# Gate arithmetic on the vector engine, the placement of one expert's scaling, and the order of gate transposes and early score products on the tensor engine

A Trainium2 kernel in raw Bass, reviewed for correctness before it was run.

## The reference

~~~python
import numpy as np
import jax
import jax.numpy as jnp
def _softmax(x, axis=-1):
    return jax.nn.softmax(x, axis=axis)
def _gelu(x):
    return jax.nn.gelu(x, approximate=True)
def _silu(x):
    return jax.nn.silu(x)
def _sigmoid(x):
    return jax.nn.sigmoid(x)
def _layernorm(x, axis=-1, eps=1e-05):
    m = jnp.mean(x, axis=axis, keepdims=True)
    v = jnp.var(x, axis=axis, keepdims=True)
    return (x - m) / jnp.sqrt(v + eps)
def _scatter_add(tgt, idx, src, axis=0):
    return tgt.at[idx].add(src)
def _segment_sum(src, seg, n):
    return jax.ops.segment_sum(src, seg, n)
kernel_name = 'mk_decoder_preln_d1_seqx_r8_98e815'
def setup_inputs(seed: int=0):
    np.random.seed(seed)
    _w = jnp.asarray
    def _rec_inputs():
        import jax
        import jax.numpy as jnp
        _rk = jax.random.key(seed)
        x = 7.22e-05 + 1 * jax.random.normal(jax.random.fold_in(_rk, 1), (32, 128, 128), jnp.float32)
        _lenS = 128 - jax.random.randint(jax.random.fold_in(_rk, 7), (32,), 0, max(1, 128 // 4) + 1, jnp.int32)
        _lenS2 = 128 - jax.random.randint(jax.random.fold_in(_rk, 8), (32,), 0, max(1, 128 // 4) + 1, jnp.int32)
        _ctx_1024P = jax.random.normal(jax.random.fold_in(_rk, 11), (32, 16, 128), jnp.float32)
        _ctx_1024c = jax.random.dirichlet(jax.random.fold_in(_rk, 511), 0.3 * jnp.ones((16,), jnp.float32), (32, 128))
        _ctx_1024t = jnp.einsum('bsk,bkd->bsd', _ctx_1024c, _ctx_1024P)
        _ctx_1024t = _ctx_1024t * jax.lax.rsqrt(jnp.mean(jnp.square(_ctx_1024t)) + 1e-12) * 0.953939
        ctx_1024 = 4.13588e-05 + 0.999923 * (_ctx_1024t + 0.3 * jax.random.normal(jax.random.fold_in(_rk, 611), (32, 128, 128), jnp.float32))
        return (x, ctx_1024)
    x, ctx_1024 = _rec_inputs()
    def _L0_attn_setup():
        import jax, jax.numpy as jnp
        import numpy as np
        OUT_DIM = 128
        key = jax.random.key(seed)
        k1, k2, k3, k4 = jax.random.split(key, 4)
        B, N, D = (4, 256, 128)
        s = 1.0 / np.sqrt(D)
        return {'x': jax.random.normal(k1, (B, N, D), dtype=jnp.float32), 'W_query': jax.random.normal(k2, (D, OUT_DIM), dtype=jnp.float32) * s, 'W_key': jax.random.normal(k3, (D, OUT_DIM), dtype=jnp.float32) * s, 'W_value': jax.random.normal(k4, (D, OUT_DIM), dtype=jnp.float32) * s}
    _L0_attn_all = _L0_attn_setup()
    _L0_attn_in = {k: v for k, v in _L0_attn_all.items() if k in ('W_query', 'W_key', 'W_value')}
    del _L0_attn_all
    def _L0_xattn_setup():
        import jax, jax.numpy as jnp
        import numpy as np
        D_MODEL = 128
        N_HEAD = 16
        D_HEAD = D_MODEL // N_HEAD
        NEG = -1000000000.0
        key = jax.random.key(seed)
        ks = jax.random.split(key, 11)
        B, T, C = (4, 256, D_MODEL)
        s = 1.0 / np.sqrt(C)
        return {'q': jax.random.normal(ks[0], (B, T, C), jnp.float32), 'k': jax.random.normal(ks[1], (B, T, C), jnp.float32), 'v': jax.random.normal(ks[2], (B, T, C), jnp.float32), 'w_q': jax.random.normal(ks[3], (C, C), jnp.float32) * s, 'b_q': jnp.zeros((C,), jnp.float32), 'w_k': jax.random.normal(ks[4], (C, C), jnp.float32) * s, 'b_k': jnp.zeros((C,), jnp.float32), 'w_v': jax.random.normal(ks[5], (C, C), jnp.float32) * s, 'b_v': jnp.zeros((C,), jnp.float32), 'w_o': jax.random.normal(ks[6], (C, C), jnp.float32) * s, 'b_o': jnp.zeros((C,), jnp.float32)}
    _L0_xattn_all = _L0_xattn_setup()
    _L0_xattn_in = {k: v for k, v in _L0_xattn_all.items() if k in ('w_q', 'b_q', 'w_k', 'b_k', 'w_v', 'b_v', 'w_o', 'b_o')}
    del _L0_xattn_all
    def _L0_ffn_setup():
        import jax, jax.numpy as jnp
        import numpy as np
        TEMPERATURE = 1.0
        TOPK = 2
        key = jax.random.key(seed)
        ks = jax.random.split(key, 6)
        S, B, H, F, E = (256, 4, 128, 512, 8)
        x = jax.random.normal(ks[0], (S, B, H), dtype=jnp.float32)
        gate_w = jax.random.normal(ks[1], (E, H), dtype=jnp.float32) * (1.0 / np.sqrt(H))
        w1 = jax.random.normal(ks[2], (E, H, F), dtype=jnp.float32) * (1.0 / np.sqrt(H))
        b1 = jnp.zeros((E, F), dtype=jnp.float32)
        w2 = jax.random.normal(ks[3], (E, F, H), dtype=jnp.float32) * (1.0 / np.sqrt(F))
        b2 = jnp.zeros((E, H), dtype=jnp.float32)
        return {'x': x, 'gate_w': gate_w, 'w1': w1, 'b1': b1, 'w2': w2, 'b2': b2}
    _L0_ffn_all = _L0_ffn_setup()
    _L0_ffn_in = {k: v for k, v in _L0_ffn_all.items() if k in ('gate_w', 'w1', 'b1', 'w2', 'b2')}
    del _L0_ffn_all
    return {'x': x, 'ctx_1024': ctx_1024, 'L0_attn_W_query': _L0_attn_in['W_query'], 'L0_attn_W_key': _L0_attn_in['W_key'], 'L0_attn_W_value': _L0_attn_in['W_value'], 'L0_xattn_w_q': _L0_xattn_in['w_q'], 'L0_xattn_b_q': _L0_xattn_in['b_q'], 'L0_xattn_w_k': _L0_xattn_in['w_k'], 'L0_xattn_b_k': _L0_xattn_in['b_k'], 'L0_xattn_w_v': _L0_xattn_in['w_v'], 'L0_xattn_b_v': _L0_xattn_in['b_v'], 'L0_xattn_w_o': _L0_xattn_in['w_o'], 'L0_xattn_b_o': _L0_xattn_in['b_o'], 'L0_ffn_gate_w': _L0_ffn_in['gate_w'], 'L0_ffn_w1': _L0_ffn_in['w1'], 'L0_ffn_b1': _L0_ffn_in['b1'], 'L0_ffn_w2': _L0_ffn_in['w2'], 'L0_ffn_b2': _L0_ffn_in['b2']}
def reference(x, ctx_1024, L0_attn_W_query, L0_attn_W_key, L0_attn_W_value, L0_xattn_w_q, L0_xattn_b_q, L0_xattn_w_k, L0_xattn_b_k, L0_xattn_w_v, L0_xattn_b_v, L0_xattn_w_o, L0_xattn_b_o, L0_ffn_gate_w, L0_ffn_w1, L0_ffn_b1, L0_ffn_w2, L0_ffn_b2):
    import jax
    import jax.numpy as jnp
    def _L0_attn_ref(x, W_query, W_key, W_value):
        import jax, jax.numpy as jnp
        import numpy as np
        OUT_DIM = 128
        q = jnp.einsum('bnd,de->bne', x, W_query)
        k = jnp.einsum('bnd,de->bne', x, W_key)
        v = jnp.einsum('bnd,de->bne', x, W_value)
        sqrt_d = jnp.sqrt(jnp.asarray(OUT_DIM, dtype=jnp.float32))
        scores = jnp.einsum('bie,bje->bij', q, k) / sqrt_d
        attn = jax.nn.softmax(scores, axis=1)
        return jnp.einsum('bij,bie->bje', attn, v)
    def _L0_xattn_ref(q, k, v, w_q, b_q, w_k, b_k, w_v, b_v, w_o, b_o):
        import jax, jax.numpy as jnp
        import numpy as np
        D_MODEL = 128
        N_HEAD = 16
        D_HEAD = D_MODEL // N_HEAD
        NEG = -1000000000.0
        B, T, C = q.shape
        qh = (q @ w_q + b_q).reshape(B, T, N_HEAD, D_HEAD).transpose(0, 2, 1, 3)
        kh = (k @ w_k + b_k).reshape(B, T, N_HEAD, D_HEAD).transpose(0, 2, 1, 3)
        vh = (v @ w_v + b_v).reshape(B, T, N_HEAD, D_HEAD).transpose(0, 2, 1, 3)
        scores = jnp.einsum('bhqd,bhkd->bhqk', qh, kh) / jnp.sqrt(jnp.asarray(D_HEAD, qh.dtype))
        causal = jnp.tril(jnp.ones((T, T), dtype=bool))
        scores = jnp.where(causal[None, None], scores, NEG)
        attn = jax.nn.softmax(scores, axis=-1)
        out = jnp.einsum('bhqk,bhkd->bhqd', attn, vh)
        out = out.transpose(0, 2, 1, 3).reshape(B, T, C)
        return out @ w_o + b_o
    def _L0_ffn_ref(x, gate_w, w1, b1, w2, b2):
        import jax, jax.numpy as jnp
        import numpy as np
        TEMPERATURE = 1.0
        TOPK = 2
        s, b, h = x.shape
        x_flat = x.reshape(s * b, h)
        logits = x_flat @ gate_w.T
        probs = jax.nn.softmax(logits / TEMPERATURE, axis=-1)
        topk_probs, topk_idx = jax.lax.top_k(probs, TOPK)
        hidden = jax.nn.relu(jnp.einsum('th,ehf->tef', x_flat, w1) + b1[None])
        all_out = jnp.einsum('tef,efh->teh', hidden, w2) + b2[None]
        gathered = jnp.take_along_axis(all_out, topk_idx[:, :, None], axis=1)
        y_flat = jnp.sum(gathered * topk_probs[:, :, None], axis=1)
        return y_flat.reshape(s, b, h)
    x = x + _L0_attn_ref(_layernorm(x, axis=-1), L0_attn_W_query, L0_attn_W_key, L0_attn_W_value)
    x = x + _L0_xattn_ref(_layernorm(x, axis=-1), ctx_1024, ctx_1024, L0_xattn_w_q, L0_xattn_b_q, L0_xattn_w_k, L0_xattn_b_k, L0_xattn_w_v, L0_xattn_b_v, L0_xattn_w_o, L0_xattn_b_o)
    x = x + _L0_ffn_ref(_layernorm(x, axis=-1), L0_ffn_gate_w, L0_ffn_w1, L0_ffn_b1, L0_ffn_w2, L0_ffn_b2)
    return x
_drawn_inputs = setup_inputs
def setup_inputs(seed=0):
    import zlib
    import numpy as np
    out = dict(_drawn_inputs(seed))
    spreads = {'L0_xattn_b_q': (0.0, 0.1),
     'L0_xattn_b_k': (0.0, 0.8),
     'L0_xattn_b_v': (0.0, 0.1),
     'L0_xattn_b_o': (0.0, 0.1),
     'L0_ffn_b1': (0.0, 0.312),
     'L0_ffn_b2': (0.0, 0.1)}
    factors = {}
    for name, (base, spread) in spreads.items():
        noise = np.random.default_rng([zlib.crc32(name.encode()), seed]).standard_normal(out[name].shape)
        drawn = base * np.exp(spread * noise) if base else spread * noise
        out[name] = jnp.asarray(drawn.astype(out[name].dtype))
    for name, factor in factors.items():
        out[name] = (out[name] * factor).astype(out[name].dtype)
    return out
~~~

## The kernel before

This version passed the check below.

Parts that the change does not touch are left out, as marked.

~~~python
from contextlib import ExitStack
import concourse.bass as bass
from concourse import mybir
F32 = mybir.dt.float32
F32R = mybir.dt.float32r
BF16 = mybir.dt.bfloat16
U32 = mybir.dt.uint32
ALU = mybir.AluOpType
ACT = mybir.ActivationFunctionType
AX_X = mybir.AxisListType.X
P = 128
NB = 4
TOK = NB * P
HEADS = 16
DH = P // HEADS
GROUPS = 4
HPG = HEADS // GROUPS
UNITS = NB * GROUPS
EXPERTS = 8
KF = 4
STEPS = EXPERTS * KF
RING = 3
LAG = 2
AHEAD = 5
MASKED = -1e30
EPS = 1e-5
SECOND_BANK = (1, 3)
W_STEPS = tuple(range(9, 17)) + tuple(range(24, 32))
NORM_UNIT = 1
GATES_STEP = 3
A_STEPS = 15
def wait(eng, sem, value):
    if not isinstance(value, int) or value > 0:
        eng.wait_ge(sem, value)
def before(p, n, ring):
    return STEPS * p + max(n - ring + 1, 0)
def decoder_layer(nc, x, ctx_in, Wq_s, Wk_s, Wv_s, w_q, b_q, w_k, b_k, w_v, b_v, w_o, b_o,
                  gate_w, w1, b1, w2, b2, out):
    B = x.shape[0]
    CHUNKS = B // NB
    SCALE_S = float(P) ** -0.5
    SCALE_X = float(DH) ** -0.5
    x_v = x.rearrange("(c b) p d -> c p b d", b=NB)
    ctx_v = ctx_in.rearrange("(c b) p d -> c p b d", b=NB)
    out_v = out.rearrange("(c b) p d -> c p b d", b=NB)
    with ExitStack() as stack:
        def sb(name, shape, dt=F32):
            return stack.enter_context(nc.sbuf_tensor(name, shape, dt))
        def sem(name):
            return stack.enter_context(nc.semaphore(name))
        identf = sb("identf", [P, P])
# ... lines 52 to 59 left out
        minus_half = sb("minus_half", [P, NB])
        expert_no = sb("expert_no", [P, EXPERTS])
        Aqk = sb("Aqk", [P, P])
        wvs = sb("wvs", [P, P])
# ... lines 64 to 76 left out
        X = sb("X", [P, 2, NB, P])
        C = sb("C", [P, NB, P])
# ... lines 79 to 83 left out
        PT = sb("PT", [P, 2, TOK])
# ... lines 85 to 103 left out
        OT = sb("OT", [P, P])
# ... lines 105 to 121 left out
        lg = sb("lg", [P, NB, EXPERTS])
        ex = sb("ex", [P, NB, EXPERTS])
        top = sb("top", [P, NB, 8])
        topi = sb("topi", [P, NB, 8], U32)
        topf = sb("topf", [P, NB, 8])
        is1 = sb("is1", [P, NB, EXPERTS])
        is2 = sb("is2", [P, NB, EXPERTS])
        gden = sb("gden", [P, NB])
        grden = sb("grden", [P, NB])
        gate = sb("gate", [P, NB, EXPERTS])
        gcol = sb("gcol", [P, P + (NB - 1) * 2 * EXPERTS])
        gT = sb("gT", [P, TOK], F32R)
        def pb(name):
            return stack.enter_context(nc.psum_tensor(name, [P, TOK], F32))
# ... lines 136 to 155 left out
        (s_ps, max_done, m_hi, mcol_ready, mT_ps, mT_ready, st_ps, exp_done, keep_done, vpad_ready, pv_ps,
         o_rec, on_ready, ot_ps, ot_ready, wo_ps, x2_done, st3_done, mv3_done, ve3_done, rs3_done, x3n_ready,
         x3T_ps, x3hi_ready, x3T_ready, x3_ready) = (
            sem(n) for n in (
                "s_ps", "max_done", "m_hi", "mcol_ready", "mT_ps", "mT_ready", "st_ps", "exp_done", "keep_done",
                "vpad_ready", "pv_ps", "o_rec", "on_ready", "ot_ps", "ot_ready", "wo_ps", "x2_done", "st3_done",
                "mv3_done", "ve3_done", "rs3_done", "x3n_ready", "x3T_ps", "x3hi_ready", "x3T_ready", "x3_ready"))
        (lg_ps, lg_copied, top_done, topi_done, ex_in_done, ex_done, topf_done, gate_step, gcol_ready, gT_ps,
         gT_ready, gb_ps, gb_ready, up_ps, relu_done, lo_ready, dn_ps, y_scaled, y_added, oT_ps, out_ready) = (
            sem(n) for n in (
                "lg_ps", "lg_copied", "top_done", "topi_done", "ex_in_done", "ex_done", "topf_done", "gate_step",
                "gcol_ready", "gT_ps", "gT_ready", "gb_ps", "gb_ready", "up_ps", "relu_done", "lo_ready", "dn_ps",
                "y_scaled", "y_added", "oT_ps", "out_ready"))
        block = stack.enter_context(nc.Block())
        def wait_apart(eng, sem, value):
            if not isinstance(value, int):
                value = eng.to_reg(value)
                eng.wait_ge(selected, 1)
# ... lines 174 to 176 left out
        def Y_of(p, e):
            return pO if isinstance(p, int) and p == CHUNKS - 1 and e % 2 else pY
        def cols_of(t, b):
            return t[:, b * P:(b + 1) * P]
# ... lines 181 to 183 left out
        def _(sp):
# ... lines 185 to 200 left out
            def spread(bd, st, slot, b, done):
                for j in range(HPG):
                    sp.dma_start(bd[32 * j:32 * j + 32, slot, :, j, :].bitcast(F32),
                                 st[32 * j:32 * j + 32, :, b * P:(b + 1) * P].bitcast(F32)).then_inc(done[slot], 16)
            def transfers(c, last, experts):
                def second_weights(first, end):
                    for e in range(first, end) if not experts else ():
                        sp.wait_ge(w_lo, e + 1)
                        sp.dma_start(w_stage[:, e, :].rearrange("p (k n) -> p k n", k=KF),
                                     w2[e].rearrange("(k p) h -> p k h", p=P)).then_inc(w2_in, 16)
                if not last:
                    wait_apart(sp, x2_done, NB * c)
                    sp.dma_start(X_of(c + 1), x_v[bass.ds(c + 1, 1)].rearrange("a p b d -> p (a b) d")).then_inc(x_in, 16)
                if not experts:
                    sp.wait_ge(bd_zeroed, 1)
                wait_apart(sp, kst_a, 2 * c + 2)
# ... lines 217 to 254 left out
        def _(pool):
# ... lines 256 to 314 left out
            def expert_step(p, n):
                e, r = divmod(n - 6, KF)
                if r == 0 and 1 <= e < EXPERTS:
                    pool.wait_ge(y_scaled, EXPERTS * p + e + 1)
                    pool.tensor_tensor(yacc[:, :], yacc[:, :], yt[:, :], ALU.add).then_inc(y_added, 1)
                    pool.wait_ge(y_added, (EXPERTS - 1) * p + e)
            def third_power(c, b):
                pool.wait_ge(ve3_done, NB * c + b + 1)
                power(ve3[:, :], rs3[:, :], 1).then_inc(rs3_done, 1)
            def body(c, last, experts):
                p = c - 1
                def step(n):
# ... lines 327 to 366 left out
        def _(act):
            def copy(dst, src):
                return act.activation(dst, src, ACT.Copy)
            def expert_step(p, n, between=None):
                if n < STEPS:
# ... lines 372 to 375 left out
                    act.activation(h_full[:, n % RING, :], pH[n % 2][:, :], ACT.Relu,
                                   bias=cols[:, B1 + n:B1 + n + 1]).then_inc(relu_done, 1)
                if between is not None:
                    between()
                if n % KF == 3 and n < STEPS:
                    e = n // KF
                    act.wait_ge(gb_ps, EXPERTS * p + e + 1)
                    wait(act, y_scaled, EXPERTS * p + max(e - 1, 0))
                    copy(Gb[:, e % 2, :], pG[:, :]).then_inc(gb_ready, 1)
            def gates_T(p):
                act.wait_ge(gT_ps, p + 1)
                wait(act, gb_ps, EXPERTS * p)
# ... lines 388 to 401 left out
            def gates_exp(p):
                act.wait_ge(ex_in_done, p + 1)
                act.activation(ex[:, :, :], ex[:, :, :], ACT.Exp).then_inc(ex_done, 1)
            def weights_hi(n):
                e = n % EXPERTS
# ... lines 407 to 411 left out
                copy(dst, w_stage[:, e, :]).then_inc(w_hi, 1)
            def body(c, last, experts):
                p = c - 1
                def step(n):
                    if experts:
                        expert_step(p, n)
                    elif n in W_STEPS:
# ... lines 419 to 423 left out
                act.activation(qk_hi[:, :], pT0[:, :], ACT.Identity, bias=cols[:, BK:BK + 1]).then_inc(qkhi_ready, 1)
                if experts:
                    gates_exp(p)
                step(0)
# ... lines 428 to 437 left out
                next(kst)
                if experts:
                    gates_T(p)
                act.wait_ge(pt_ps, c + 1)
                copy(PTs[:, :, :].rearrange("p b n -> p (b n)"), pO[:, :]).then_inc(pts_ready, 1)
# ... lines 443 to 468 left out
                for u in range(UNITS):
# ... lines 470 to 472 left out
                    act.activation(PT[:, u % 2, :], pT[u % 2][:, :], ACT.Exp, scale=SCALE_X).then_inc(exp_done, 1)
                    if g == 0 and b >= 2:
                        third_T(c, b - 2)
                    if g == 3 and b + 1 < NB:
                        m_T(b + 1)
                    step(A_STEPS + u)
                    if g == 1 and b >= 1:
                        o_T(b - 1)
                third_T(c, NB - 2)
                if experts:
                    expert_step(p, 31, lambda: o_T(NB - 1))
                else:
                    step(31)
                    o_T(NB - 1)
                if not last:
                    first_T(c + 1)
                third_T(c, NB - 1)
# ... lines 490 to 499 left out
            for n in range(STEPS):
                if n == GATES_STEP:
                    gates_T(CHUNKS - 1)
                expert_step(CHUNKS - 1, n)
        @block.vector
        def _(dve):
# ... lines 506 to 509 left out
            def norm_aggregate(i):
# ... lines 511 to 514 left out
                dve.wait_ge(ln_agg, i)
                dve.tensor_scalar(ve1[:, :], mv1[:, :, 1], EPS, None, ALU.add).then_inc(ln_ve, 1)
            def norm_apply(src, i, batches=range(NB)):
                dve.wait_ge(ln_rstd, i)
                for b in batches:
                    ins = dve.tensor_scalar(xn[:, b, :], src[:, b, :], mv1[:, b, 0:1], rs1[:, b:b + 1],
                                            ALU.subtract, ALU.mult)
                if b == NB - 1:
                    ins.then_inc(xn_ready, 1)
# ... lines 524 to 547 left out
                dve.tensor_copy(t[:, :, :].rearrange("p g n -> p (g n)"), src)
            dve.tensor_copy(expert_rows[:, :], Gb[:, 1, 0:EXPERTS]).then_inc(cast_done, 1)
            def weights_lo(n):
                e = n % EXPERTS
                hi, lo = (w1_hi[:, e], w1_lo[:, e]) if n < EXPERTS else (
                    t[:, e].rearrange("p k n -> p (k n)") for t in (w2_hi, w2_lo))
                dve.wait_ge(w_hi, n + 1)
                dve.tensor_tensor(lo, w_stage[:, e, :], hi.bitcast(F32), ALU.subtract).then_inc(w_lo, 1)
            def expert_scale(p, e):
                dve.wait_ge(dn_ps, STEPS * p + KF * (e + 1))
                dve.wait_ge(gb_ready, EXPERTS * p + e + 1)
                if e == 0:
                    wait(dve, oT_ps, p)
                else:
                    wait(dve, y_added, (EXPERTS - 1) * p + e - 1)
                dve.scalar_tensor_tensor(out=(yacc if e == 0 else yt)[:, :], in0=Y_of(p, e)[:, :],
                                         scalar=cols[:, B2 + e:B2 + e + 1], in1=Gb[:, e % 2, :],
                                         op0=ALU.add, op1=ALU.mult).then_inc(y_scaled, 1)
            def expert_step(p, n):
                e, r = divmod(n - LAG - KF + 1, KF)
                last = isinstance(p, int) and p == CHUNKS - 1
                if r == 0 and e >= 1 and not last:
                    expert_scale(p, e)
                if n < STEPS:
                    dve.wait_ge(relu_done, STEPS * p + n + 1)
                    wait(dve, dn_ps, before(p, n, RING))
                    dve.tensor_tensor(h_lo[:, n % RING, :], h_full[:, n % RING, :], h_hi[:, n % RING, :].bitcast(F32),
                                      ALU.subtract).then_inc(lo_ready, 1)
                if r == 0 and e >= 0 and last:
                    expert_scale(p, e)
            def out_add(p):
                dve.wait_ge(oT_ps, p + 1)
                v = x2[:, bass.ds((p + 1) % 2, 1), :, :].rearrange("p a b d -> p (a b d)")
                dve.tensor_tensor(v, pG[:, :], v, ALU.add).then_inc(out_ready, 1)
            def third_x2(c, b):
                v = x2[:, bass.ds((c + 1) % 2, 1), b, :].rearrange("p a d -> p (a d)")
                dve.wait_ge(wo_ps, NB * c + b + 1)
                dve.wait_ge(x1b_ready, c + 1)
                if b == 0:
                    wait(dve, out_done, 16 * (c - 1))
                dve.tensor_tensor(v, pG[:, 0:P], X_of(c)[:, b, :], ALU.add).then_inc(x2_done, 1)
                wait_apart(dve, x2_done, NB * c + b + 1)
                dve.bn_stats(st3[:, :], v).then_inc(st3_done, 1)
                wait_apart(dve, st3_done, NB * c + b + 1)
                dve.bn_aggr(mv3[:, :], st3[:, :]).then_inc(mv3_done, 1)
                dve.wait_ge(mv3_done, NB * c + b + 1)
                dve.tensor_scalar(ve3[:, :], mv3[:, 1:2], EPS, None, ALU.add).then_inc(ve3_done, 1)
            def third_norm(c, b):
                dve.wait_ge(rs3_done, NB * c + b + 1)
                wait(dve, x3T_ps, NB * c + b)
                v = x2[:, bass.ds((c + 1) % 2, 1), b, :].rearrange("p a d -> p (a d)")
                dve.tensor_scalar(x3n[:, :], v, mv3[:, 0:1], rs3[:, :], ALU.subtract, ALU.mult).then_inc(x3n_ready, 1)
            def third_T(c, b):
                dve.wait_ge(x3T_ps, NB * c + b + 1)
                dve.wait_ge(x3hi_ready, NB * c + b + 1)
                dve.wait_ge(vpad_ready, NB * c + b + 1)
                dve.tensor_copy(x3T[:, b * P:(b + 1) * P], pG[:, 0:P]).then_inc(x3T_ready, 1)
                dve.wait_ge(x3T_ready, NB * c + b + 1)
                hi, lo = (t[:, bass.ds(c % 2, 1), b * P:(b + 1) * P].rearrange("p a n -> p (a n)") for t in (x3_hi, x3_lo))
                dve.tensor_tensor(lo, x3T[:, b * P:(b + 1) * P], hi.bitcast(F32), ALU.subtract).then_inc(x3_ready, 1)
            def gates_softmax(c):
                wait_apart(dve, lg_copied, c + 1)
                for b in range(NB):
                    ins = dve.max(top[:, b, :], lg[:, b, :])
                ins.then_inc(top_done, 1)
                dve.wait_ge(top_done, c + 1)
                dve.tensor_tensor(ex[:, :, :], lg[:, :, :], top[:, :, 0:1].to_broadcast([P, NB, EXPERTS]),
                                  ALU.subtract).then_inc(ex_in_done, 1)
            def gates_top(c):
                for b in range(NB):
                    ins = dve.max_index(topi[:, b, :], top[:, b, :], lg[:, b, :])
                ins.then_inc(topi_done, 1)
                dve.wait_ge(topi_done, c + 1)
                dve.tensor_copy(topf[:, :, :], topi[:, :, :]).then_inc(topf_done, 1)
                dve.wait_ge(topf_done, c + 1)
                number = expert_no[:, :].unsqueeze(1).to_broadcast([P, NB, EXPERTS])
                dve.tensor_tensor(is1[:, :, :], number, topf[:, :, 0:1].to_broadcast([P, NB, EXPERTS]), ALU.is_equal)
                dve.tensor_tensor(is2[:, :, :], number, topf[:, :, 1:2].to_broadcast([P, NB, EXPERTS]),
                                  ALU.is_equal).then_inc(gate_step, 1)
                dve.wait_ge(gate_step, 5 * c + 1)
                dve.tensor_tensor(is1[:, :, :], is1[:, :, :], is2[:, :, :], ALU.add)
                dve.wait_ge(ex_done, c + 1)
                dve.tensor_reduce(gden[:, :], ex[:, :, :], AX_X, ALU.add).then_inc(gate_step, 1)
                dve.wait_ge(gate_step, 5 * c + 2)
                dve.reciprocal(grden[:, :], gden[:, :])
                dve.tensor_tensor(is1[:, :, :], is1[:, :, :], ex[:, :, :], ALU.mult).then_inc(gate_step, 1)
                dve.wait_ge(gate_step, 5 * c + 3)
                dve.tensor_tensor(gate[:, :, :], is1[:, :, :], grden[:, :].unsqueeze(2).to_broadcast([P, NB, EXPERTS]),
                                  ALU.mult).then_inc(gate_step, 1)
                dve.wait_ge(gate_step, 5 * c + 4)
                both = gcol[:, 0:2 * EXPERTS * NB].rearrange("p (b n) -> p b n", b=NB)
                hi = both[:, :, 0:EXPERTS]
                wait(dve, gT_ps, c)
                dve.tensor_copy(hi.bitcast(F32R), gate[:, :, :]).then_inc(gate_step, 1)
                dve.wait_ge(gate_step, 5 * c + 5)
                dve.tensor_tensor(both[:, :, EXPERTS:2 * EXPERTS], gate[:, :, :], hi, ALU.subtract).then_inc(gcol_ready, 1)
            def context_T(c):
                dve.wait_ge(cT_ps, c + 1)
                dve.tensor_copy(cT[:, :], pT1[:, :]).then_inc(cT_ready, 1)
            def body(c, last, experts):
                p = c - 1
                def step(n):
                    if experts:
                        expert_step(p, n)
                    elif n in W_STEPS:
                        weights_lo(W_STEPS.index(n))
                def low(ps, bias, i):
                    dve.wait_ge(ps, c + 1)
                    dve.wait_ge(qkhi_ready, i)
                    dve.scalar_tensor_tensor(out=qk_lo[:, :], in0=pT0[:, :], scalar=cols[:, bias:bias + 1],
                                             in1=qk_hi[:, :].bitcast(F32), op0=ALU.add,
                                             op1=ALU.subtract).then_inc(qklo_ready, 1)
                low(k_ps, BK, 2 * c + 1)
                dve.wait_ge(ss_ps, c + 1)
                dve.tensor_reduce(smx[:, :], tiles(pS), AX_X, ALU.max).then_inc(smax_done, 1)
                dve.wait_ge(smax_done, c + 1)
                dve.tensor_scalar(nmx[:, :], smx[:, :], -SCALE_S, None, ALU.mult).then_inc(nmx_ready, 1)
                dve.wait_ge(vx_ps, c + 1)
                wait(dve, lg_ps, c)
                wait(dve, x3_ready, NB * c)
                dve.tensor_tensor(V4[:, :, :], tiles(pT1), bv[:, :].unsqueeze(1).to_broadcast([P, NB, P]),
                                  ALU.add).then_inc(vx_ready, 1)
                dve.wait_ge(vs_ps, c + 1)
                dve.tensor_copy(Vs[:, :, :].rearrange("p b n -> p (b n)"), pO[:, :]).then_inc(vs_ready, 1)
# ... lines 672 to 676 left out
                stack(Kst, kst_ps, kst_d, 1)
                if experts:
                    gates_top(p)
                step(1)
                dve.wait_ge(p_ready, c + 1)
                dve.reciprocal(srden[:, :], sden[:, :]).then_inc(srden_done, 1)
                stack(Kst, kst_ps, kst_d, 3)
                step(2)
# ... lines 685 to 687 left out
                for b in range(NB):
                    ins = dve.scalar_tensor_tensor(out=X_of(c)[:, b, :], in0=cols_of(pS, b), scalar=srden[:, b:b + 1],
                                                   in1=X_of(c)[:, b, :], op0=ALU.mult, op1=ALU.add)
                ins.then_inc(x1_done, 1)
                wait_apart(dve, x1_done, c + 1)
                norm_stats(X_of(c), 2 * c + 2)
                step(4)
                if experts:
                    expert_scale(p, 0)
                norm_aggregate(2 * c + 2)
                step(5)
# ... lines 699 to 707 left out
                stack(Qst, qst_ps, qst_d, 3)
                def unit_max(t):
                    b, g = divmod(t, GROUPS)
                    dve.wait_ge(s_ps, UNITS * c + t + 1)
                    bank = pO if t in SECOND_BANK else pS
                    dve.tensor_reduce(mx[:, b % 2, GROUPS * g:GROUPS * g + HPG], tiles(bank), AX_X,
                                      ALU.max).then_inc(max_done, 1)
                    if g == GROUPS - 1:
                        dve.wait_ge(max_done, UNITS * c + t + 1)
                        wait(dve, mT_ps, NB * c + b)
                        dve.tensor_scalar(mcol[:, 0:HEADS], mx[:, b % 2, :], -1.0, None, ALU.mult).then_inc(m_hi, 1)
                        dve.wait_ge(m_hi, NB * c + b + 1)
                        dve.scalar_tensor_tensor(out=mcol[:, HEADS:2 * HEADS], in0=mx[:, b % 2, :], scalar=-1.0,
                                                 in1=mcol[:, 0:HEADS], op0=ALU.mult,
                                                 op1=ALU.subtract).then_inc(mcol_ready, 1)
                def normalise(b):
                    i = NB * c + b + 1
                    heads = pO[:, 0:2 * P].rearrange("p (h n) -> p h n", h=HEADS)
                    dve.wait_ge(pv_ps, UNITS * c + GROUPS * (b + 1))
                    dve.reciprocal(rden[:, :], heads[:, :, DH]).then_inc(o_rec, 1)
                    dve.wait_ge(o_rec, i)
                    wait(dve, ot_ps, i - 1)
                    dve.tensor_tensor(On[:, :].rearrange("p (h d) -> p h d", h=HEADS), heads[:, :, 0:DH],
                                      rden[:, :].unsqueeze(2).to_broadcast([P, HEADS, DH]),
                                      ALU.mult).then_inc(on_ready, 1)
                unit_max(0)
                step(12)
                unit_max(1)
                unit_max(2)
                step(13)
                unit_max(3)
                unit_max(4)
                step(14)
                for u in range(UNITS):
                    b, g = divmod(u, GROUPS)
                    if u + AHEAD < UNITS:
                        unit_max(u + AHEAD)
                    if g == 0 and b >= 2:
                        third_T(c, b - 2)
                    if g == 2 and b >= 1:
                        third_x2(c, b - 1)
                    if g == 3 and b >= 1:
                        third_norm(c, b - 1)
                    step(A_STEPS + u)
                    if g == 0 and b >= 1:
                        normalise(b - 1)
                    if u == NORM_UNIT and not last:
                        wait_apart(dve, x_in, 16 * (c + 2))
                        norm_stats(X_of(c + 1), 2 * c + 3)
                        norm_aggregate(2 * c + 3)
                    if u == NORM_UNIT + 1 and not last:
                        norm_apply(X_of(c + 1), 2 * c + 3, range(2))
                    if u == NORM_UNIT + 2 and not last:
                        norm_apply(X_of(c + 1), 2 * c + 3, range(2, NB))
                normalise(NB - 1)
                third_T(c, NB - 2)
                step(31)
                third_x2(c, NB - 1)
                if not last:
                    context_T(c + 1)
                step(33)
# ... lines 769 to 773 left out
                gates_softmax(c)
                if experts:
                    out_add(p)
            context_T(0)
# ... lines 778 to 788 left out
        def _(pe):
            last_G = [None, None]
            def take_G(reader, count):
                if last_G[0] is not None:
                    wait(pe, *last_G)
                last_G[0], last_G[1] = reader, count
# ... lines 795 to 804 left out
            def down(p, n):
# ... lines 806 to 808 left out
                if k == 0:
                    behind = isinstance(p, int) and p == CHUNKS - 1 and e > 0
                    wait(pe, y_scaled, EXPERTS * p + e - behind)
                rh, rl = h_hi[:, n % RING, :], h_lo[:, n % RING, :]
# ... lines 813 to 816 left out
            def spread_gate(p, n):
                if n % KF == 3 and n < STEPS:
                    e = n // KF
                    pe.wait_ge(gT_ready, p + 1)
                    take_G(gb_ready, EXPERTS * p + e + 1)
                    pe.matmul(pG[:, :], expert_rows[:, e:e + 1].to_broadcast([P, P]), gT[:, :],
                              start=True, stop=True).then_inc(gb_ps, 1)
            def expert_step(p, n, between=None, behind=None):
                if n < STEPS:
                    up(p, n)
                if between is not None:
                    between()
                if LAG <= n < STEPS + LAG:
                    down(p, n - LAG)
                if behind is not None:
                    behind()
                spread_gate(p, n)
# ... lines 834 to 837 left out
            def products(bank, lhsT, rhs, done):
                for b in range(NB):
                    mm = pe.matmul(cols_of(bank, b), lhsT(b), rhs(b), start=True, stop=True)
                mm.then_inc(done, 1)
            def gates_T(p):
                pe.wait_ge(gcol_ready, p + 1)
                take_G(gT_ready, p + 1)
                transposes(pG, lambda b: gcol[:, 2 * EXPERTS * b:2 * EXPERTS * b + P], gT_ps)
            def out_T(p):
                pe.wait_ge(y_added, (EXPERTS - 1) * (p + 1))
                take_G(out_ready, p + 1)
                transposes(pG, lambda b: cols_of(yacc, b), oT_ps)
            def first_T(c):
                pe.wait_ge(xn_ready, 2 * c + 1)
                wait(pe, exp_done, UNITS * c)
                transposes(pT0, lambda b: xn[:, b, :], xT_ps)
            def context_T(c):
                pe.wait_ge(c_in, 16 * (c + 1))
                transposes(pT1, lambda b: C[:, b, :], cT_ps)
            def self_queries(c):
                pe.wait_ge(xnT_ready, 2 * c + 1)
# ... lines 859 to 863 left out
            def self_values(c):
                wait(pe, on_ready, NB * c)
                products(pO, lambda b: cols_of(xnT, b), lambda b: wvs[:, :], vs_ps)
            def body(c, last, experts):
                p = c - 1
                def step(n, between=None, behind=None):
                    if experts:
                        expert_step(p, n, between, behind)
                    else:
                        for products_of in (between, behind):
                            if products_of is not None:
                                products_of()
                pe.wait_ge(gt_ready, c + 1)
                products(pS, lambda b: cols_of(xnT, b), lambda b: cols_of(GT, b), ss_ps)
                products(pT1, lambda b: cols_of(cT, b), lambda b: wvx[:, :], vx_ps)
                step(0)
                def stack(hi_sel, lo_sel, g, done):
                    bank = pT[g % 2]
                    pe.matmul(bank[:, :], hi_sel[:, g, :], qk_hi[:, :], start=True, stop=False)
                    pe.matmul(bank[:, :], lo_sel[:, g, :], qk_lo[:, :], start=False, stop=True).then_inc(done, 1)
                step(1)
                pe.wait_ge(qklo_ready, 2 * c + 1)
                stack(k_hi_sel, k_lo_sel, 0, kst_ps)
                pe.wait_ge(vx_ready, c + 1)
                stack(k_hi_sel, k_lo_sel, 1, kst_ps)
                step(2)
                pe.wait_ge(kst_a, 2 * c + 1)
                stack(k_hi_sel, k_lo_sel, 2, kst_ps)
                pe.wait_ge(kst_d, 2 * c + 1)
                stack(k_hi_sel, k_lo_sel, 3, kst_ps)
                if experts:
                    gates_T(p)
                pe.wait_ge(p_ready, c + 1)
                pe.wait_ge(vs_ready, c + 1)
                transposes(pO, lambda b: cols_of(Ps, b), pt_ps)
                step(3)
                pe.wait_ge(pts_ready, c + 1)
                products(pS, lambda b: PTs[:, b, :], lambda b: Vs[:, b, :], pvs_ps)
                for n in range(4, 9):
                    step(n)
                pe.wait_ge(xn_ready, 2 * c + 2)
                transposes(pO, lambda b: xn[:, b, :], xT_ps)
                def queries():
                    pe.wait_ge(xnT_ready, 2 * c + 2)
                    pe.wait_ge(kst_a, 2 * c + 2)
                    pe.matmul(pT0[:, :], wqx[:, :], xnT[:, :], start=True, stop=True).then_inc(q_ps, 1)
                step(9, queries)
                step(10)
                pe.wait_ge(qklo_ready, 2 * c + 2)
                stack(q_hi_sel, q_lo_sel, 0, qst_ps)
                pe.wait_ge(kst_d, 2 * c + 2)
                stack(q_hi_sel, q_lo_sel, 1, qst_ps)
                step(11)
                pe.wait_ge(qst_a, 2 * c + 1)
                stack(q_hi_sel, q_lo_sel, 2, qst_ps)
                pe.wait_ge(qst_d, 2 * c + 1)
                stack(q_hi_sel, q_lo_sel, 3, qst_ps)
                def scores(t):
                    b, g = divmod(t, GROUPS)
                    if g == 0:
# ... lines 924 to 930 left out
                    pe.matmul(bank[:, :], Qst[:, g, b * P:(b + 1) * P],
                              Kbd[:, b % 2, g, :, :].rearrange("p h k -> p (h k)"), start=True, stop=False)
                    pe.matmul(tiles(bank), identb[:, :], maskb[:, :].unsqueeze(1).to_broadcast([P, HPG, P]),
                              start=False, stop=True).then_inc(s_ps, 1)
                def maxima_T(b):
# ... lines 936 to 938 left out
                def scores_T(u):
# ... lines 940 to 947 left out
                    for j in range(HPG):
                        h = HPG * g + j
                        mm = pe.matmul(bank[:, j * P:(j + 1) * P], head_rows[:, h:h + 1].to_broadcast([P, P]),
                                       mT[:, b % 2, :], start=False, stop=(j == HPG - 1))
                    mm.then_inc(st_ps, 1)
# ... lines 953 to 957 left out
                        if b == 0:
                            pe.wait_ge(max_done, UNITS * c + SECOND_BANK[-1] + 1)
                        wait(pe, on_ready, NB * c + b)
                    for j in range(HPG):
                        h = HPG * g + j
                        half = h // 8
                        mm = pe.matmul(cols_of(pO, half), PT[:, u % 2, j * P:(j + 1) * P],
                                       Vpad[:, b % 2, h, :], start=(h % 8 == 0), stop=(h % 8 == 7))
                    mm.then_inc(pv_ps, 1)
                def o_T(b):
                    pe.wait_ge(on_ready, NB * c + b + 1)
                    take_G(ot_ready, NB * c + b + 1)
                    pe.transpose(pG[:, 0:P], On[:, :], identf[:, :]).then_inc(ot_ps, 1)
                def project(b):
                    take_G(x2_done, NB * c + b + 1)
                    pe.matmul(pG[:, 0:P], OT[:, :], wo[:, :], start=True, stop=True).then_inc(wo_ps, 1)
                def third_T(b):
                    pe.wait_ge(x3n_ready, NB * c + b + 1)
                    take_G(x3T_ready, NB * c + b + 1)
                    pe.transpose(pG[:, 0:P], x3n[:, :], identf[:, :]).then_inc(x3T_ps, 1)
                scores(0)
                step(12)
                scores(1)
                scores(2)
                step(13)
                scores(3)
                scores(4)
                step(14, lambda: maxima_T(0))
                for u in range(UNITS):
                    b, g = divmod(u, GROUPS)
                    if u == 0:
                        scores(u + AHEAD)
                    scores_T(u)
                    if 0 < u < UNITS - AHEAD:
                        scores(u + AHEAD)
                    if g == 3 and b + 1 < NB:
                        maxima_T(b + 1)
                    if g == 0 and b >= 2:
                        third_T(b - 2)
                    def between():
                        if g == 1 and b >= 1:
                            o_T(b - 1)
                        if u >= 1:
                            values(u - 1)
                    step(A_STEPS + u, between)
                    if g == 1 and b >= 1:
                        project(b - 1)
                values(UNITS - 1)
                def behind():
                    o_T(NB - 1)
                    if not last:
                        first_T(c + 1)
                step(31, lambda: third_T(NB - 2), behind)
                step(32)
                project(NB - 1)
                if not last:
                    context_T(c + 1)
                step(33)
                if not last:
                    self_queries(c + 1)
                    self_values(c + 1)
                third_T(NB - 1)
                if not last:
                    context_keys(c + 1)
                pe.wait_ge(x3T_ready, NB * (c + 1))
# ... lines 1023 to 1026 left out
                mm.then_inc(lg_ps, 1)
                if experts:
                    out_T(p)
            pe.wait_ge(ident_ready, 1)
# ... lines 1031 to 1054 left out
            for n in range(STEPS + LAG):
                if n == GATES_STEP:
                    gates_T(CHUNKS - 1)
                expert_step(CHUNKS - 1, n)
            out_T(CHUNKS - 1)
_INS = ['x', 'ctx_1024', 'L0_attn_W_query', 'L0_attn_W_key', 'L0_attn_W_value', 'L0_xattn_w_q', 'L0_xattn_b_q',
        'L0_xattn_w_k', 'L0_xattn_b_k', 'L0_xattn_w_v', 'L0_xattn_b_v', 'L0_xattn_w_o', 'L0_xattn_b_o',
        'L0_ffn_gate_w', 'L0_ffn_w1', 'L0_ffn_b1', 'L0_ffn_w2', 'L0_ffn_b2']
def kernel(**inputs):
# ... lines 1064 to 1069 left out
    for name in _INS:
        a = _np.ascontiguousarray(inputs[name])
        arrays[f"in_{name}_dram"] = a
        args.append(nc.dram_tensor(f"in_{name}_dram", a.shape, _mybir.dt.from_np(a.dtype), kind="ExternalInput").ap())
    out = nc.dram_tensor("out_0_dram", inputs['x'].shape, _mybir.dt.float32, kind="ExternalOutput").ap()
# ... lines 1075 to 1078 left out
~~~

## The change

The change shortens waits on the critical path of the decoder layer. In `gates_top` the softmax denominator and its reciprocal are computed beside the index conversion, so that the vector operations up to `is1 + is2` wait on an older result, and `gate_step` now counts seven per chunk. Expert 2's scaling is taken out of the regular step and placed between score maxima. The first score products and the self-attention transposes are issued earlier on the tensor engine, so that their readers start sooner.

~~~diff
--- before.py
+++ after.py
@@ -26,8 +26,9 @@
 EPS = 1e-5
 SECOND_BANK = (1, 3)
 W_STEPS = tuple(range(9, 17)) + tuple(range(24, 32))
 NORM_UNIT = 1
+APART = (0, 2)
 GATES_STEP = 3
 A_STEPS = 15
 def wait(eng, sem, value):
     if not isinstance(value, int) or value > 0:
@@ -565,9 +566,9 @@
                                          op0=ALU.add, op1=ALU.mult).then_inc(y_scaled, 1)
             def expert_step(p, n):
                 e, r = divmod(n - LAG - KF + 1, KF)
                 last = isinstance(p, int) and p == CHUNKS - 1
-                if r == 0 and e >= 1 and not last:
+                if r == 0 and e >= 0 and e not in APART and not last:
                     expert_scale(p, e)
                 if n < STEPS:
                     dve.wait_ge(relu_done, STEPS * p + n + 1)
                     wait(dve, dn_ps, before(p, n, RING))
@@ -616,31 +617,32 @@
             def gates_top(c):
                 for b in range(NB):
                     ins = dve.max_index(topi[:, b, :], top[:, b, :], lg[:, b, :])
                 ins.then_inc(topi_done, 1)
+                dve.wait_ge(ex_done, c + 1)
+                dve.tensor_reduce(gden[:, :], ex[:, :, :], AX_X, ALU.add).then_inc(gate_step, 1)
                 dve.wait_ge(topi_done, c + 1)
                 dve.tensor_copy(topf[:, :, :], topi[:, :, :]).then_inc(topf_done, 1)
+                dve.wait_ge(gate_step, 7 * c + 1)
+                dve.reciprocal(grden[:, :], gden[:, :]).then_inc(gate_step, 1)
+                number = expert_no[:, :].unsqueeze(1).to_broadcast([P, NB, EXPERTS])
                 dve.wait_ge(topf_done, c + 1)
-                number = expert_no[:, :].unsqueeze(1).to_broadcast([P, NB, EXPERTS])
                 dve.tensor_tensor(is1[:, :, :], number, topf[:, :, 0:1].to_broadcast([P, NB, EXPERTS]), ALU.is_equal)
                 dve.tensor_tensor(is2[:, :, :], number, topf[:, :, 1:2].to_broadcast([P, NB, EXPERTS]),
                                   ALU.is_equal).then_inc(gate_step, 1)
-                dve.wait_ge(gate_step, 5 * c + 1)
-                dve.tensor_tensor(is1[:, :, :], is1[:, :, :], is2[:, :, :], ALU.add)
-                dve.wait_ge(ex_done, c + 1)
-                dve.tensor_reduce(gden[:, :], ex[:, :, :], AX_X, ALU.add).then_inc(gate_step, 1)
-                dve.wait_ge(gate_step, 5 * c + 2)
-                dve.reciprocal(grden[:, :], gden[:, :])
-                dve.tensor_tensor(is1[:, :, :], is1[:, :, :], ex[:, :, :], ALU.mult).then_inc(gate_step, 1)
-                dve.wait_ge(gate_step, 5 * c + 3)
-                dve.tensor_tensor(gate[:, :, :], is1[:, :, :], grden[:, :].unsqueeze(2).to_broadcast([P, NB, EXPERTS]),
+                dve.wait_ge(gate_step, 7 * c + 2)
+                dve.tensor_tensor(gate[:, :, :], ex[:, :, :], grden[:, :].unsqueeze(2).to_broadcast([P, NB, EXPERTS]),
                                   ALU.mult).then_inc(gate_step, 1)
-                dve.wait_ge(gate_step, 5 * c + 4)
+                dve.wait_ge(gate_step, 7 * c + 3)
+                dve.tensor_tensor(is1[:, :, :], is1[:, :, :], is2[:, :, :], ALU.add).then_inc(gate_step, 1)
+                dve.wait_ge(gate_step, 7 * c + 5)
+                dve.tensor_tensor(gate[:, :, :], is1[:, :, :], gate[:, :, :], ALU.mult).then_inc(gate_step, 1)
+                dve.wait_ge(gate_step, 7 * c + 6)
                 both = gcol[:, 0:2 * EXPERTS * NB].rearrange("p (b n) -> p b n", b=NB)
                 hi = both[:, :, 0:EXPERTS]
                 wait(dve, gT_ps, c)
                 dve.tensor_copy(hi.bitcast(F32R), gate[:, :, :]).then_inc(gate_step, 1)
-                dve.wait_ge(gate_step, 5 * c + 5)
+                dve.wait_ge(gate_step, 7 * c + 7)
                 dve.tensor_tensor(both[:, :, EXPERTS:2 * EXPERTS], gate[:, :, :], hi, ALU.subtract).then_inc(gcol_ready, 1)
             def context_T(c):
                 dve.wait_ge(cT_ps, c + 1)
                 dve.tensor_copy(cT[:, :], pT1[:, :]).then_inc(cT_ready, 1)
@@ -730,14 +732,16 @@
                     dve.tensor_tensor(On[:, :].rearrange("p (h d) -> p h d", h=HEADS), heads[:, :, 0:DH],
                                       rden[:, :].unsqueeze(2).to_broadcast([P, HEADS, DH]),
                                       ALU.mult).then_inc(on_ready, 1)
                 unit_max(0)
+                unit_max(1)
                 step(12)
-                unit_max(1)
                 unit_max(2)
+                unit_max(3)
+                if experts:
+                    expert_scale(p, 2)
+                unit_max(4)
                 step(13)
-                unit_max(3)
-                unit_max(4)
                 step(14)
                 for u in range(UNITS):
                     b, g = divmod(u, GROUPS)
                     if u + AHEAD < UNITS:
@@ -890,13 +894,13 @@
                 pe.wait_ge(kst_a, 2 * c + 1)
                 stack(k_hi_sel, k_lo_sel, 2, kst_ps)
                 pe.wait_ge(kst_d, 2 * c + 1)
                 stack(k_hi_sel, k_lo_sel, 3, kst_ps)
-                if experts:
-                    gates_T(p)
                 pe.wait_ge(p_ready, c + 1)
                 pe.wait_ge(vs_ready, c + 1)
                 transposes(pO, lambda b: cols_of(Ps, b), pt_ps)
+                if experts:
+                    gates_T(p)
                 step(3)
                 pe.wait_ge(pts_ready, c + 1)
                 products(pS, lambda b: PTs[:, b, :], lambda b: Vs[:, b, :], pvs_ps)
                 for n in range(4, 9):
@@ -975,13 +979,12 @@
                     pe.wait_ge(x3n_ready, NB * c + b + 1)
                     take_G(x3T_ready, NB * c + b + 1)
                     pe.transpose(pG[:, 0:P], x3n[:, :], identf[:, :]).then_inc(x3T_ps, 1)
                 scores(0)
+                scores(1)
                 step(12)
-                scores(1)
                 scores(2)
-                step(13)
-                scores(3)
+                step(13, lambda: scores(3))
                 scores(4)
                 step(14, lambda: maxima_T(0))
                 for u in range(UNITS):
                     b, g = divmod(u, GROUPS)
~~~

## The check

The check is the build for the chip, then a run in the instruction-level simulator with its race detector on. The run must end, and the outputs must be finite and agree with the reference within bounds. The ways it can end:

A. it passes
B. a data race: two accesses to the same memory (SBUF, PSUM or DRAM) that nothing orders, a PSUM bank conflict among them
C. a semaphore race: a wait that different increments can meet, or an increment or clear that is not ordered with a wait and can change what the wait sees
D. deadlock or hang: instructions wait on each other for ever, whether the build finds the cycle, the simulator stops, or the run times out
E. NaN or inf turns up in an output or on the way
F. wrong values: finite, but they differ from the reference by more than the check allows
G. a read of memory that was never written or still holds another tile's data, or an access out of bounds
H. the build refuses the kernel: no space, an operand or instruction that the hardware rules do not allow, or a check of the builder such as low-precision accumulation
I. the chip stops the program with an error

## The review, before the run

**gate_step counts.** One call of `gates_top` now increments in this order: `gden` 1, `grden` 2, `is2` 3, `gate = ex * grden` 4, `is1 + is2` 5, `is1 * gate` 6, `hi` 7. That is seven per call, which matches the base `7 * c`. The waits are:
- +1 before the reciprocal.
- +2 before `grden` is read.
- +3 before `is1` and `is2` are read; `is1` carries no increment but precedes `is2` on the same engine.
- +5 before `is1 * gate`, which covers increments 4 and 5.
- +6 before `hi` and +7 before the low part.

Waits +2 and +5 are no longer each on a fresh chain. At +2, `is2`'s increment may also be outstanding. All increments come from the vector engine in program order, so the second cannot be passed by the third. The passing version relies on the same property with `relu_done` and `max_done`. No shown line of another engine uses `gate_step`.

**Buffers in gates_top.** `gate` is rewritten at increment 4; the previous chunk's last reader is the low-part subtract, which precedes increment 2 on the same engine, and the wait for +2 covers it. `ex` is read after `ex_done` and rewritten only in the later `gates_softmax`. `is1` holds 0 or 1, so moving the reciprocal product ahead of the mask does not change the value. Waiting for `ex_done` earlier is safe, because `gates_exp` needs only `ex_in_done` from the previous `gates_softmax`.

**Which experts are scaled.** `divmod(n - 5, 4)` gives e=0 at n=5, e=1 at 9, e=2 at 13 and e=7 at 33. `APART` removes 0 and 2. Expert 0 keeps its call after `step(4)`, and expert 2 gets one before `unit_max(4)`. The order of `y_scaled` stays 0 to 7. The tail (`last`) uses its own branch, and the first chunk is guarded by `if experts`.

**Deadlock around expert 2.** The scaling waits for `dn_ps` at 32p+12, which is `down(11)` in tensor step 13. That step runs `up(13)`, `scores(3)`, `down(11)`.
- `scores(3)` needs bank `pO` free from unit 1, and `unit_max(1)` now precedes vector step 12.
- `unit_max(3)` needs `scores(3)`, which comes before `down(11)`.
- `down(11)` needs `h_lo(11)`, already done.
- `down(12)`, in tensor step 14, needs `y_scaled` 8p+3. The vector engine gives it before `unit_max(4)`.
- `scores(4)` needs `unit_max(2)`, or at most `unit_max(3)`; both come before the scaling.
- `h_lo(13)` now follows `unit_max(4)`, but its first tensor reader is `down(13)` in step 15.

No cycle appears. `yt` is protected by `y_added` at 7p+1. `Gb[:, 0]` is protected because expert 4's copy waits for `y_scaled` 8p+3.

**Banks.** `scores(1)` writes `pO` before step 12. The previous contents, the transposed `xn`, were read out before `xnT_ready` 2c+2, which `queries` waits for. `values` still waits for `max_done` through unit 3.

**gates_T after the Ps transposes.** The tensor engine now waits for `p_ready` and `vs_ready` before the gate transposes, while the scalar engine waits for `gT_ps` before `pt_ps`. Those two scalar waits are adjacent apart from the copy to `gT` and its wait for `gb_ps`, so `p_ready` cannot come from scalar work after them. `vs_ready` precedes `gates_top`. The `take_G` sequence is unchanged, since the moved transposes use `pO`. `gT_ready` still precedes the spread in step 3.

**First chunk.** Tensor `step` still runs `between`, so `scores(3)` is issued. Vector `weights_lo(4)` now follows `unit_max(4)`.

The least trusted place is the sync queue there. If it waited for `w_lo` 5 before spreading batch 1 of `Kbd`, the run would hang. Those lines are not shown. The old order already needed that spread before `weights_lo(5)`, so only a cut at exactly that expert would break it.

Shapes, dtypes and broadcasts are those of the old code.

Chances: A 0.90, B 0.03, C 0.015, D 0.035, E 0.003, F 0.01, G 0.003, H 0.003, I 0.001.

Forecast: A.

## The result

The version passed the check.

## Which parts matter

Each of these was run through the same check:

- the change without its part at lines 569 to 623 (from `if r == 0 and e >= 1 and not last:`) of the kernel before: deadlocked ("DeadlockException: Deadlock detected! / simulate(): machine quiescent with 17 timeline(s) still parked — deadlock: /   core 0 I-1091: parked on SemWait { wait: SyncWait { sync_type: semaphore, id: 195, ant_name: Some("gT_ps"), wait_mode: sem_ge_imm, wait_value: Some(1), wait_reg: None }, receive_overhead_ns: 8 }")
- the change without its part at lines 627 to 637 (from `dve.wait_ge(gate_step, 5 * c + 1)`) of the kernel before: failed with a data race ("RaceCondition: Single-core race (core 0) / READ(is1) without proper synchronization with prior op WRITE(is1) which is DVE instruction #196, but this READ is only synchronized with DVE instructions through #194. / Prior Instruction I-2675 : DVE TensorTensor wait:S[topf_done]>=1 out=[dt.float32@is1_set:[[32, 128], [1, 32]]] in=[dt.float32@expert_no_set:[[8, 128], [0, 4], [1, 8]], dt.float32@topf_set:[[32, 128], [8, 4], [0, 8]]] op=AluOpType.is_equal ")
- the change without its part at lines 642 to 739 (from `dve.wait_ge(gate_step, 5 * c + 5)`) of the kernel before: failed with a data race ("RaceCondition: Single-core race (core 0) / READ(gcol) without proper synchronization with prior op WRITE(gcol) which is DVE instruction #201, but this READ is only synchronized with DVE instructions through #200. / Prior Instruction I-2684 : DVE TensorCopy wait:S[gate_step]>=6 out=[dt.float32r@gcol_set:[[176, 128], [16, 4], [1, 8]]] in=[dt.float32@gate_set:[[32, 128], [1, 32]]]  update:S[gate_step]++1")

## Why

**gate_step.** One call of `gates_top` now makes seven increments: `gden` 1, `grden` 2, `is2` 3, `gate = ex * grden` 4, `is1 + is2` 5, `is1 * gate` 6, `hi` 7. The base `7 * c` matches, and each wait names its producer. `7 * c + 2` covers `grden`, `7 * c + 3` covers `is1` and `is2`, and `7 * c + 5` covers both inputs of the mask product. `7 * c + 6` covers the final `gate`, and `7 * c + 7` covers the `hi` half of `gcol`. All increments come from the vector engine in program order.

Three runs show how tight this is.

With the old lines 627 to 637 kept, `dve.wait_ge(gate_step, 5 * c + 1)` is already met by the early `gden` reduction. The detector reports `READ(is1)` ordered only through instruction #194, while the write is #196. Counting back from `is1`, #195 is the reciprocal and #194 the `topf` copy. Program order on one engine was not accepted as order.

With the old `5 * c + 5` kept before the last subtract, the copy into `hi` (#201) is not covered. The read is ordered only through #200, the mask product.

With the part at lines 569 to 623 left out, the two early increments are gone. On the first call `is2` brings the count to 1, and the vector engine next waits for `7 * c + 2`, which is 2. The increments that could raise it come later in its own code. `gcol_ready` comes at the end of `gates_top`, so the tensor engine stays in `gates_T` and gives no `gT_ps`. The printed wait for `gT_ps` at 1 fits the scalar engine's `gates_T(0)`; the message prints only this one of 17 parked timelines.

**Numbers.** `is1` is 0 or 1 after the sum, so masking after the multiplication by `grden` gives the same values as masking before it.

**Expert 2.** `e not in APART` removes it from vector step 13, and `expert_scale(p, 2)` stands before `unit_max(4)`. It waits for `dn_ps` at 32p+12, which is `down(11)` in tensor step 13, after `scores(3)`. `scores(3)` uses the second bank, whose last reader `unit_max(1)` now precedes vector step 12. The scaling raises `y_scaled` to 8p+3, which `down(12)` needs in tensor step 14.

A small slip would deadlock this (not run). In tensor code order, `down(12)` in step 14 precedes `scores(5)`. If the scaling came after `unit_max(5)`, the vector engine would wait for `scores(5)` while the tensor engine waited in `down(12)` for that scaling.

**Tensor reorder.** `gates_T(p)` now follows the transposes into `pO`. The `take_G` sequence over `pG` is unchanged, and the gate transposes are still issued before step 3's `spread_gate`, which waits for `gT_ready`. On the scalar engine the wait for `gT_ps` precedes the wait for `pt_ps`. The tensor engine now produces them in the other order, which requires that `p_ready` and `vs_ready` need no later scalar work.

**Not settled.** No run leaves out the two tensor-engine hunks. The run that restored the vector order around `unit_max` stopped at the `gcol` race in `gates_top(0)`, so it says nothing of that order beside the expert steps or of expert 2's new place. Those rest on the full version's pass and on the reading above.

## On a chip

The pass does not show a chip run or any gain in time. The Trainium skill's page "VectorE: DVE Perf Modes" says a same-engine read after a write can be stale on trn2 without a semaphore, so the `gate_step` waits matter there too. That `scores(1)` fills `pO` while `unit_max(0)` reads `pS`, two separate bank-sized tensors, rests on the code and the simulator's pass.

## The review in hindsight

The forecast was right, and the deciding step was the first: numbering the seven increments and matching every wait to its producer. Two of the three runs with a part left out failed on exactly those waits, with races on `is1` and `gcol`. The other, a deadlock, is explained by the loss of the two early increments that this list counts as 1 and 2.

The walk through tensor step 13, with `scores(3)` before `down(11)` and the scaling before `down(12)`, agrees with the pass, but no run isolates it. The review put the least trust in the sync queue's `w_lo` waits. The runs with a part left out do not change those waits; the failures they show are at `gate_step`, which the review had already closed by count.

## What to carry to other kernels

When a change alters how many increments a loop trip makes on a shared semaphore, renumber every wait and write the list out beside its producers. A wait left too low can be met early by another increment and become a race, as on `is1` and `gcol`; a wait whose missing increments come only later in the waiting engine's own code never returns. Program order on the vector engine does not replace the wait: the race detector rejected it, and the skill's VectorE page reports stale reads on trn2.
